# Layered pairwise embedding interactions followed by a three-layer MLP

A Trainium2 kernel in raw Bass, and a series of changes to it. Each change is traced through the code, then its result is given.

The kernel handles the rows in blocks of 128: gpsimd gathers 16 embeddings of width 256 per row into alternating halves of `x_rows`, tensor transposes them into `t_ps`, and scalar copies them to `xt`. Vector and gpsimd form products of field pairs, which tensor contracts with the first layer's weights, and scalar rectifies them before they are summed into the first 16 values of `z_all`. Layers 1 and 2 multiply projected fields `y` by the previous layer's values into the 16 channels of `outer`, and each channel is rectified and summed into `z_all`. Groups of four blocks then pass through the MLP, with a separate tail for the last group. The five engine programs are unrolled and overlap neighbouring blocks, and they are ordered only by counting semaphores, whose thresholds are computed by helpers such as `tile`, `part`, `piece` and `z_count`.

## The inputs

The reference program's inputs, by name, type and shape:

~~~text
dense_ctx: float32 [2048, 16]
ids: int32 [2048, 16]
tbl_0: float32 [1000, 256]
tbl_1: float32 [1250, 256]
tbl_2: float32 [1000, 256]
tbl_3: float32 [12500, 256]
tbl_4: float32 [1000, 256]
tbl_5: float32 [1250, 256]
tbl_6: float32 [1250, 256]
tbl_7: float32 [12500, 256]
tbl_8: float32 [1000, 256]
tbl_9: float32 [12500, 256]
tbl_10: float32 [12500, 256]
tbl_11: float32 [12500, 256]
tbl_12: float32 [1250, 256]
tbl_13: float32 [1250, 256]
tbl_14: float32 [12500, 256]
tbl_15: float32 [1250, 256]
W_top1: float32 [64, 512]
b_top1: float32 [512]
W_top2: float32 [512, 256]
b_top2: float32 [256]
W_top3: float32 [256, 1]
L0_rec_Ws: float32 [3, 16, 256]
L0_rec_bs: float32 [3, 16]
~~~

## The kernel

This version passes the check below.

~~~python
from contextlib import ExitStack
import numpy as np
import concourse.bass as bass
from concourse import mybir
F32 = mybir.dt.float32
I32 = mybir.dt.int32
U32 = mybir.dt.uint32
ALU = mybir.AluOpType
ACT = mybir.ActivationFunctionType
P = 128
NF = 16
E = 256
HALVES = 2
NL = 3
NQ = 4
QF = NF // NQ
GROUPS = 4
GR = P // GROUPS
BANK = 512
BLOCK = QF * QF * P
UNITS = ((1, 0), (2, 0), (2, 1), (3, 0), (3, 1), (3, 2))
NU = len(UNITS)
PARTS = ("u0", "u1", "u2", "sq", "u3", "u4", "u5", "i0", "i1")
PAIRS = (("u0", "u1"), ("u2", "sq"), ("u3", "u4"), ("u5",), ("i0", "i1"))
LAST_PARTS = ("u0", "u1", "u2", "sq", "u3", "i0", "u4", "i1", "u5")
LAST_PAIRS = (("u0", "u1"), ("u2", "sq"), ("u3", "u4"), ("i0", "i1"), ("u5",))
NPARTS, NPAIRS = len(PARTS), len(PAIRS)
TILES = NQ * HALVES
TBANK = {(0, 0): 2, (0, 1): 2, (1, 0): 2, (1, 1): 0, (2, 0): 1, (2, 1): 2, (3, 0): 0, (3, 1): 1}
TFORMER = {(0, 0): (2, 1), (0, 1): (0, 0), (1, 0): (0, 1), (1, 1): (3, 0),
           (2, 0): (3, 1), (2, 1): (1, 0), (3, 0): (1, 1), (3, 1): (2, 0)}
FIRST_TBANK = TBANK | {(0, 0): 0, (0, 1): 1}
FIRST_TFORMER = {(1, 1): (0, 0), (2, 0): (0, 1), (2, 1): (1, 0), (3, 0): (1, 1), (3, 1): (2, 0)}
FIRST_READ = (1, 0)
WARM = {"first": 28, "second": 22, "last": 14, "tail": 10, "end": 8}
PROD_RING = 3
INTRA = 6
VECTOR_INNER = (1,)
PIECES = 2
OP = NF // PIECES
SLICES = 4
TURN = ("feat", "mlp_a", "mlp_b", "yt", "mlp_c")
MLP_SLOTS = ("mlp_a", "mlp_b", "mlp_c")
MLP_GROUP = 4
MLP_STEPS = 7
TAIL_GROUPS = (3, 1)
LAST_OP = 4
TAIL_MOVERS = (("scalar",) * 6 + ("vector",),
               ("scalar", "vector", "scalar", "vector", "scalar", "vector", "scalar"))
VECTOR_SUMS = {(2, 1): 4, (2, 2): 8, (1, 1): 7, (1, 2): 6}
def build(nc, tables, ids, w0t, w12t, bias0, bias12, dense, w1, b1, w2, b2, w3,
          identity, sel0, fold, y_out):
    NB = ids.shape[1] // NF
    H1, H2 = w1.shape[1], w2.shape[2]
    M1, M2 = H1 // P, H2 // P
    KH = w1.shape[0]
    ND = dense.shape[0]
    NT = NB // MLP_GROUP - 1
    LAST = NB - 1
    MC = MLP_GROUP * P
    with ExitStack() as ctx:
        def sb(name, shape, dt=F32):
            return ctx.enter_context(nc.sbuf_tensor(name, shape, dt))
        def ps(name, shape):
            return ctx.enter_context(nc.psum_tensor(name, shape, F32))
        def sem(name):
            return ctx.enter_context(nc.semaphore(name))
        x_rows = sb("x_rows", [P, 2, NF, E])
        xt = sb("xt", [P, 2, HALVES, NF, P])
        sq = sb("sq", [P, HALVES, NF * P])
        prod = sb("prod", [P, PROD_RING, HALVES, BLOCK])
        intra = sb("intra", [P, 2, HALVES, 2, INTRA * P])
        relu0 = sb("relu0", [P, 2, BANK])
        zs_sb = sb("zs_sb", [P, P])
        yt_sb = sb("yt_sb", [P, QF, P])
        z_all = sb("z_all", [P, 2, NL, NF])
        y_last = sb("y_last", [P, QF, GROUPS, 2, NF])
        outer = sb("outer", [P, PIECES, OP, NF * NF])
        feat = sb("feat", [KH, NB * P])
        h1 = sb("h1", [P, M1, MC])
        h2 = sb("h2", [P, M2, MC])
        y_row = sb("y_row", [1, MC])
        zeros = sb("zeros", [P, 1])
        ids_sb = sb("ids_sb", [P, NB * NF], I32)
        w0_sb = sb("w0_sb", [P, HALVES, 2, GR])
        w12_sb = sb("w12_sb", [P, HALVES, GR])
        bias0_sb = sb("bias0_sb", [P, 1])
        bias12_sb = sb("bias12_sb", [P, 2, NF])
        ident = sb("ident", [P, P])
        sel0_sb = sb("sel0_sb", [P, 3, GR])
        fold_sb = sb("fold_sb", [P, NF])
        w1_sb = sb("w1_sb", [KH, H1])
        b1_sb = sb("b1_sb", [P, M1])
        w2_sb = sb("w2_sb", [P, M1, H2])
        b2_sb = sb("b2_sb", [P, M2])
        w3_sb = sb("w3_sb", [P, M2])
        t_ps = ps("t_ps", [P, 3, QF, P])
        z_ps = ps("z_ps", [P, 2, BANK])
        y_ps = ps("y_ps", [P, QF, GROUPS, 2, NF])
        turn_ps = ps("turn_ps", [P, BANK])
        zs_ps = ps("zs_ps", [P, BANK])
        ident_loaded = sem("ident_loaded")
        setup_loaded = sem("setup_loaded")
        ids_first = sem("ids_first")
        ids_loaded = sem("ids_loaded")
        mlp_loaded = sem("mlp_loaded")
        gathered = [[sem(f"gathered{par}{q}") for q in range(NQ)] for par in range(2)]
        transposed = sem("transposed")
        copied = sem("copied")
        squared = sem("squared")
        multiplied = sem("multiplied")
        pool_multiplied = sem("pool_multiplied")
        intra_first = sem("intra_first")
        intra_done = sem("intra_done")
        intra_shared = sem("intra_shared")
        contracted = sem("contracted")
        rectified = sem("rectified")
        summed = sem("summed")
        zs_moved = sem("zs_moved")
        folded = sem("folded")
        z0_moved = sem("z0_moved")
        z_ready = sem("z_ready")
        y_turned = sem("y_turned")
        outer_done = sem("outer_done")
        y_copied = sem("y_copied")
        pool_outer = sem("pool_outer")
        sliced = sem("sliced")
        zeroed = sem("zeroed")
        vector_summed = sem("vector_summed")
        vector_moved = sem("vector_moved")
        turn_ready = sem("turn_ready")
        turn_moved = sem("turn_moved")
        tail_ready = sem("tail_ready")
        tail_moved = sem("tail_moved")
        stored = sem("stored")
        SETUP_LOADS = 6
        MLP_LOADS = 6
        GATHER = 16 * QF
        block = ctx.enter_context(nc.Block())
        def tile(b, q, half):
            return TILES * b + HALVES * q + half
        def pairs_of(b):
            return LAST_PAIRS if b == LAST else PAIRS
        def part(b, name):
            return NPARTS * b + (LAST_PARTS if b == LAST else PARTS).index(name)
        def tbank(b, q, half):
            return (FIRST_TBANK if b == 0 else TBANK)[q, half]
        def copies(b, q, half):
            return tile(b, q, 1 - half if (b, q) == (0, FIRST_READ[0]) else half) + 1
        def weights_of(names):
            return 1 if "sq" in names else 3 - len(names) if len(names) == 1 else 0
        def pair_no(b, k):
            return NPAIRS * b + k
        def product(b, u, half):
            return HALVES * (NU * b + u) + half
        def last_unit():
            return x_rows[:, (LAST - 1) % 2, :, :].rearrange("p (h f) e -> p h (f e)", h=HALVES)
        def unit_part(m):
            return part(m // NU, f"u{m % NU}")
        def vector_sums(b, layer):
            return VECTOR_SUMS.get((NB - b, layer), 0)
        def z_count(b, layer):
            n = 2 * NF * b + NF * layer
            return n - vector_count(b, layer)
        def vector_count(b, layer):
            return sum(n for (back, at), n in VECTOR_SUMS.items() if (NB - back, at) <= (b, layer))
        def slices(b, layer):
            return 0 if (b, layer) == (LAST - 1, 2) else SLICES
        def op(b):
            return LAST_OP if b == LAST else OP
        def piece(b, layer, o):
            return 2 * PIECES * b + NF // op(b) * (layer - 1) + o // op(b)
        def mlp_slot(frame, kind):
            t, at = divmod(frame - MLP_GROUP - 1, MLP_GROUP)
            s = MLP_SLOTS.index(kind)
            if t < 0 or frame > LAST:
                return None
            if kind == "mlp_c":
                done = t if frame == LAST else t - 1
                return (done, M1 + M2, range(M2)) if done >= 0 and (at == 0 or frame == LAST) else None
            if at < 2:
                return t, 2 * at + s, range(1)
            if frame == LAST:
                return t, M1 + s, range(M1)
            return t, M1 + at - 2, range(M1 // 2 * s, M1 // 2 * (s + 1))
        def ends_step(frame, kind):
            at = mlp_slot(frame, kind)
            return at is not None and at[2].stop in (1, M2 if at[1] == M1 + M2 else M1)
        def has_turn(frame, kind):
            if kind == "feat":
                return 0 <= frame - 2 < NB
            if kind in MLP_SLOTS:
                return ends_step(frame, kind)
            return frame < NB
        def turn(frame, kind):
            before = sum(has_turn(f, k) for f in range(frame) for k in TURN)
            return before + sum(has_turn(frame, k) for k in TURN[:TURN.index(kind)])
        def mlp_turn(t, i):
            for frame in range(NB):
                for kind in MLP_SLOTS:
                    if ends_step(frame, kind) and mlp_slot(frame, kind)[:2] == (t, i):
                        return turn(frame, kind)
        def tail_moves(g, i, engine):
            return sum(TAIL_MOVERS[at // MLP_STEPS][at % MLP_STEPS] == engine for at in range(MLP_STEPS * g + i))
        def wait_tail_moved(waiter, g, i):
            engine = TAIL_MOVERS[g][i]
            moved = {"scalar": tail_moved, "vector": vector_moved}[engine]
            waiter.wait_ge(moved, tail_moves(g, i + 1, engine))
        def tail_bank(g, i):
            lo, hi = tail_columns(g)
            n = hi - lo
            if i == M1 + M2:
                at = 0 if g == 0 else MC - n
                return t_ps[0:1, 2, :, :].rearrange("p f s -> p (f s)")[:, at:at + n]
            if g == 0 and i < 3:
                return t_ps[:, i, :, :].rearrange("p f s -> p (f s)")[:, 0:n]
            if g == 0:
                return (z_ps[:, 0, 0:n], z_ps[:, 1, 0:n], zs_ps[:, 0:n])[i - 3]
            if i < 2:
                return t_ps[:, i, :, :].rearrange("p f s -> p (f s)")[:, 0:n]
            return (z_ps[:, 0, 0:n], z_ps[:, 1, 0:n], zs_ps[:, 0:n], turn_ps[:, 0:n])[i - 2]
        def tail_columns(g):
            first = sum(TAIL_GROUPS[:g]) * P
            return first, first + TAIL_GROUPS[g] * P
        @block.sync
        def _(sp):
            sp.dma_start(ids_sb[:, 0:NF], ids[:, 0:NF]).then_inc(ids_first, 16)
            sp.dma_start(ident[:, :], identity).then_inc(ident_loaded, 16)
            sp.wait_ge(gathered[0][0], GATHER)
            sp.dma_start(ids_sb[:, NF:], ids[:, NF:]).then_inc(ids_loaded, 16)
            sp.dma_start(w0_sb[:, :, :, :], w0t).then_inc(setup_loaded, 16)
            sp.dma_start(bias0_sb[:, :], bias0).then_inc(setup_loaded, 16)
            sp.dma_start(sel0_sb[:, :, :], sel0).then_inc(setup_loaded, 16)
            sp.dma_start(w12_sb[:, :, :], w12t).then_inc(setup_loaded, 16)
            sp.dma_start(bias12_sb[:, :, :], bias12).then_inc(setup_loaded, 16)
            sp.dma_start(fold_sb[:, :], fold).then_inc(setup_loaded, 16)
            sp.wait_ge(gathered[0][NQ - 1], GATHER)
            sp.dma_start(feat[KH - ND:KH, :], dense).then_inc(mlp_loaded, 16)
            sp.dma_start(w1_sb[:, :], w1).then_inc(mlp_loaded, 16)
            sp.dma_start(b1_sb[:, :], b1).then_inc(mlp_loaded, 16)
            sp.dma_start(w2_sb[:, :, :], w2).then_inc(mlp_loaded, 16)
            sp.dma_start(b2_sb[:, :], b2).then_inc(mlp_loaded, 16)
            sp.dma_start(w3_sb[:, :], w3).then_inc(mlp_loaded, 16)
            for t in range(NT):
                sp.wait_ge(turn_moved, mlp_turn(t, MLP_STEPS - 1) + 1)
                sp.dma_start(y_out[:, t * MC:(t + 1) * MC], y_row[:, :]).then_inc(stored, 16)
            for g in range(len(TAIL_GROUPS)):
                lo, hi = tail_columns(g)
                wait_tail_moved(sp, g, MLP_STEPS - 1)
                sp.dma_start(y_out[:, NT * MC + lo:NT * MC + hi], y_row[:, lo:hi]).then_inc(stored, 16)
            sp.wait_ge(stored, 16 * (NT + len(TAIL_GROUPS)))
        @block.gpsimd
        def _(pool):
            def gather(b, first, last):
                if not b < NB:
                    return
                par = b % 2
                for f in range(first, last):
                    if b >= 2 and (f == first or f % QF == 0):
                        pool.wait_ge(transposed, tile(b - 2, f // QF, 1) + 1)
                    pool.indirect_dma_start(
                        out=x_rows[:, par, f, :], out_offset=None, in_=tables[f],
                        in_offset=bass.IndirectOffsetOnAxis(ap=ids_sb[:, NF * b + f:NF * b + f + 1].bitcast(U32), axis=0),
                    ).then_inc(gathered[par][f // QF], 16)
            def inner_pairs(b, pair, apart):
                pool.wait_ge(copied, tile(b, 2 * pair + 1, 1) + 1)
                pool.wait_ge(contracted, part(b - 1, f"i{pair}") + 1)
                x = xt[:, b % 2, :, 2 * pair * QF:(2 * pair + 2) * QF, :].rearrange("p h (q i) s -> p h q (i s)", i=QF)
                q = 1 if pair == 0 and b in VECTOR_INNER else 0
                for d in apart:
                    at = sum(QF - nearer for nearer in range(1, d)) * P
                    n = (QF - d) * P
                    pool.tensor_tensor(intra[:, pair, :, q:, at:at + n], x[:, :, q:, 0:n],
                                       x[:, :, q:, d * P:d * P + n], ALU.mult).then_inc(intra_done, 1)
            def multiply_last_unit(half):
                q, r = UNITS[NU - 1]
                pool.wait_ge(copied, tile(LAST, q, half) + 1)
                pool.wait_ge(transposed, tile(LAST - 1, NQ - 1, 1) + 1)
                pool.tensor_tensor(
                    last_unit()[:, half, :].rearrange("p (f g s) -> p f g s", f=QF, g=QF),
                    xt[:, LAST % 2, half, q * QF:(q + 1) * QF, :].unsqueeze(2).to_broadcast([P, QF, QF, P]),
                    xt[:, LAST % 2, half, r * QF:(r + 1) * QF, :].unsqueeze(1).to_broadcast([P, QF, QF, P]),
                    ALU.mult).then_inc(pool_multiplied, 1)
            def outer_last(layer):
                if layer == 1:
                    pool.wait_ge(y_copied, 1)
                    pool.wait_ge(z0_moved, NB)
                pool.wait_ge(z_ready, z_count(LAST, layer - 1))
                pool.wait_ge(vector_summed, vector_count(LAST, layer - 1))
                y = y_last[:, :, :, layer - 1, :].rearrange("p f c o -> p (f c) o")
                out = outer[:, :, :, :].rearrange("p k i (f g) -> p f (k i) g", f=NF)
                for g in range(NF - SLICES, NF):
                    pool.tensor_scalar(out[:, :, :, g], y, z_all[:, LAST % 2, layer - 1, g:g + 1], None,
                                       ALU.mult).then_inc(pool_outer, 1)
            pool.wait_ge(ids_first, 16)
            gather(0, 0, NF)
            pool.wait_ge(ids_loaded, 16)
            gather(1, 0, NF)
            gather(2, 0, QF)
            for b in range(1, NB):
                inner_pairs(b, 0, (1,))
                gather(b + 1, QF, 2 * QF)
                inner_pairs(b, 0, (2, 3))
                gather(b + 1, 2 * QF, 3 * QF)
                inner_pairs(b, 1, (1,))
                gather(b + 1, 3 * QF, NF)
                inner_pairs(b, 1, (2, 3))
                gather(b + 2, 0, QF)
            multiply_last_unit(0)
            multiply_last_unit(1)
            outer_last(1)
            outer_last(2)
        @block.vector
        def _(dve):
            def multiply(b, u):
                q, r = UNITS[u]
                par = b % 2
                m = NU * b + u
                for half in range(HALVES):
                    if (b, q, half) == (0, *FIRST_READ):
                        dve.wait_ge(transposed, tile(b, q, half) + 1)
                    else:
                        dve.wait_ge(copied, copies(b, q, half))
                    if half == 0 and m >= PROD_RING:
                        dve.wait_ge(contracted, unit_part(m - PROD_RING) + 1)
                    dve.tensor_tensor(
                        prod[:, m % PROD_RING, half, :].rearrange("p (f g s) -> p f g s", f=QF, g=QF),
                        t_ps[:, tbank(b, q, half), :, :].unsqueeze(2).to_broadcast([P, QF, QF, P]),
                        xt[:, par, half, r * QF:(r + 1) * QF, :].unsqueeze(1).to_broadcast([P, QF, QF, P]),
                        ALU.mult).then_inc(multiplied, 1)
            def inner_pairs_first(q):
                dve.wait_ge(copied, tile(0, q, 1) + 1)
                x = xt[:, 0, :, q * QF:(q + 1) * QF, :].rearrange("p h i s -> p h (i s)")
                at = 0
                for d in (1, 2, 3):
                    n = (QF - d) * P
                    dve.tensor_tensor(intra[:, q // 2, :, q % 2, at:at + n], x[:, :, 0:n], x[:, :, d * P:d * P + n],
                                      ALU.mult).then_inc(intra_first, 1)
                    at += n
            def inner_pairs_shared(b):
                if b not in VECTOR_INNER:
                    return
                dve.wait_ge(copied, tile(b, 0, 1) + 1)
                dve.wait_ge(contracted, part(b - 1, "i0") + 1)
                x = xt[:, b % 2, :, 0:QF, :].rearrange("p h i s -> p h (i s)")
                at = 0
                for d in (1, 2, 3):
                    n = (QF - d) * P
                    dve.tensor_tensor(intra[:, 0, :, 0, at:at + n], x[:, :, 0:n], x[:, :, d * P:d * P + n],
                                      ALU.mult).then_inc(intra_shared, 1)
                    at += n
            def outer_piece(b, layer, o):
                if not 0 <= b < NB:
                    return
                n = op(b)
                m = NF - slices(b, layer)
                if m < NF and b < LAST:
                    dve.wait_ge(sliced, SLICES * (2 * b + layer))
                else:
                    if layer == 1:
                        dve.wait_ge(z0_moved, b + 1)
                        dve.wait_ge(y_turned, b + 1)
                        if b == LAST:
                            dve.wait_ge(y_copied, 1)
                    dve.wait_ge(z_ready, z_count(b, layer - 1))
                    dve.wait_ge(vector_summed, vector_count(b, layer - 1))
                y = y_ps[:, :, :, layer - 1, o:o + n].rearrange("p f c o -> p o (f c)")
                dve.tensor_tensor(
                    outer[:, o // OP, o % OP:o % OP + n, :].rearrange("p o (f g) -> p o f g", f=NF)[:, :, :, 0:m],
                    y.unsqueeze(3).to_broadcast([P, n, NF, m]),
                    z_all[:, b % 2, layer - 1, 0:m].unsqueeze(1).unsqueeze(1).to_broadcast([P, n, NF, m]),
                    ALU.mult).then_inc(outer_done, 1)
            def outer_pieces(b, layer):
                for o in range(0, NF, op(b)):
                    outer_piece(b, layer, o)
            def vector_sum(b, layer, first, last):
                dve.wait_ge(zeroed, 1)
                for o in range(first, last):
                    dve.wait_ge(outer_done, piece(b, layer, o) + 1)
                    if b == LAST:
                        dve.wait_ge(pool_outer, SLICES * layer)
                    dve.scalar_tensor_tensor(
                        outer[:, o // OP, o % OP, :], outer[:, o // OP, o % OP, :],
                        bias12_sb[:, layer - 1, o:o + 1], zeros[:, :].to_broadcast([P, NF * NF]), ALU.add, ALU.max,
                        accum_out=z_all[:, b % 2, layer, o:o + 1]).then_inc(vector_summed, 1)
            def tail_vector_move(g, i):
                lo, hi = tail_columns(g)
                src = tail_bank(g, i)
                dve.wait_ge(tail_ready, MLP_STEPS * g + i + 1)
                if i == M1 + M2:
                    dve.wait_ge(stored, 16 * NT)
                    dve.tensor_copy(y_row[:, lo:hi], src).then_inc(vector_moved, 1)
                    return
                out, bias = (h1[:, i, lo:hi], b1_sb[:, i:i + 1]) if i < M1 else (h2[:, i - M1, lo:hi], b2_sb[:, i - M1:i - M1 + 1])
                dve.tensor_scalar(out, src, bias, 0.0, ALU.add, ALU.max).then_inc(vector_moved, 1)
            dve.memset(zeros[:, :], 0.0).then_inc(zeroed, 1)
            for frame in range(LAST):
                b = frame
                if b == 0:
                    inner_pairs_first(0)
                multiply(b, 0)
                if b == 0:
                    inner_pairs_first(1)
                multiply(b, 1)
                multiply(b, 2)
                if b == 0:
                    inner_pairs_first(2)
                outer_pieces(b - 1, 1)
                multiply(b, 3)
                multiply(b, 4)
                multiply(b, 5)
                if b == 0:
                    inner_pairs_first(3)
                inner_pairs_shared(b)
                outer_pieces(b - 1, 2)
            multiply(LAST, 0)
            multiply(LAST, 1)
            multiply(LAST, 2)
            multiply(LAST, 3)
            outer_pieces(LAST - 1, 1)
            multiply(LAST, 4)
            vector_sum(LAST - 1, 1, 12, 16)
            outer_pieces(LAST - 1, 2)
            vector_sum(LAST - 1, 2, 8, 16)
            outer_pieces(LAST, 1)
            vector_sum(LAST, 1, 9, 16)
            outer_pieces(LAST, 2)
            vector_sum(LAST, 2, 10, 16)
            tail_vector_move(0, 6)
            tail_vector_move(1, 1)
            tail_vector_move(1, 3)
            tail_vector_move(1, 5)
        @block.scalar
        def _(act):
            def copy_tile(b, q, half):
                if not b < NB:
                    return
                act.wait_ge(transposed, tile(b, q, half) + 1)
                if (b, q, half) == (0, *FIRST_READ):
                    act.wait_ge(multiplied, product(b, 0, half) + 1)
                if (q, half) == (0, 0) and b >= 2:
                    act.wait_ge(multiplied, product(b - 1, 0, 0))
                    act.wait_ge(turn_ready, turn(b - 2, "yt") + 1)
                    if b == 2:
                        act.wait_ge(intra_first, 3 * NQ)
                    else:
                        act.wait_ge(intra_done, INTRA * (b - 2))
                    if b - 2 in VECTOR_INNER:
                        act.wait_ge(intra_shared, 3 * (VECTOR_INNER.index(b - 2) + 1))
                act.activation(xt[:, b % 2, half, q * QF:(q + 1) * QF, :], t_ps[:, tbank(b, q, half), :, :],
                               ACT.Copy).then_inc(copied, 1)
            def square(b, half):
                if half == 0:
                    act.wait_ge(copied, tile(b, 3, 1) + 1)
                    if b > 0:
                        act.wait_ge(contracted, part(b - 1, "sq") + 1)
                act.activation(sq[:, half, :], xt[:, b % 2, half, :, :].rearrange("p f s -> p (f s)"),
                               ACT.Square).then_inc(squared, 1)
            def rectify(b, k):
                if not 0 <= b < NB:
                    return
                m = pair_no(b, k)
                act.wait_ge(contracted, part(b, pairs_of(b)[k][-1]) + 1)
                if m >= 2:
                    act.wait_ge(summed, m - 1)
                n = INTRA * 2 // GROUPS * P if pairs_of(b)[k][0] == "i0" else BANK
                act.activation(relu0[:, m % 2, 0:n], z_ps[:, m % 2, 0:n], ACT.Relu,
                               bias=bias0_sb[:, :]).then_inc(rectified, 1)
            def move_zs(b):
                if not 0 <= b < NB:
                    return
                act.wait_ge(summed, pair_no(b, NPAIRS - 1) + 1)
                act.activation(zs_sb[:, :], zs_ps[:, 0:P], ACT.Copy).then_inc(zs_moved, 1)
            def move_z0(b):
                if not 0 <= b < NB:
                    return
                act.wait_ge(folded, b + 1)
                act.activation(z_all[:, b % 2, 0, :], zs_ps[:, P:P + NF], ACT.Copy).then_inc(z0_moved, 1)
            def move_yt(b):
                if not b < NB:
                    return
                act.wait_ge(turn_ready, turn(b, "yt") + 1)
                act.activation(yt_sb[:, :, :].rearrange("p f s -> p (f s)"), turn_ps[:, :],
                               ACT.Copy).then_inc(turn_moved, 1)
            def slice_outer(b, layer):
                if b < 0 or slices(b, layer) == 0:
                    return
                if layer == 1:
                    act.wait_ge(z0_moved, b + 1)
                    act.wait_ge(y_turned, b + 1)
                if layer == 2 or b > 0:
                    act.wait_ge(z_ready, z_count(b, layer - 1))
                y = y_ps[:, :, :, layer - 1, :].rearrange("p f c o -> p o (f c)")
                out = outer[:, :, :, :].rearrange("p k i (f g) -> p (k i) f g", f=NF)
                for g in range(NF - SLICES, NF):
                    act.activation(out[:, :, :, g], y, ACT.Copy,
                                   scale=z_all[:, b % 2, layer - 1, g:g + 1]).then_inc(sliced, 1)
            def sum_outer(b, layer, first, last):
                if not 0 <= b < NB:
                    return
                for o in range(first, min(last, NF - vector_sums(b, layer))):
                    if o == first or o % op(b) == 0:
                        act.wait_ge(outer_done, piece(b, layer, o) + 1)
                        if b == LAST:
                            act.wait_ge(pool_outer, SLICES * layer)
                    act.activation(outer[:, o // OP, o % OP, :], outer[:, o // OP, o % OP, :], ACT.Relu,
                                   bias=bias12_sb[:, layer - 1, o:o + 1],
                                   accum_out=z_all[:, b % 2, layer, o:o + 1]).then_inc(z_ready, 1)
            def move_feat(b):
                if not 0 <= b < NB:
                    return
                act.wait_ge(turn_ready, turn(b + 2, "feat") + 1)
                act.activation(feat[0:NL * NF, b * P:(b + 1) * P], turn_ps[0:NL * NF, 0:P],
                               ACT.Copy).then_inc(turn_moved, 1)
            def copy_y_last():
                act.wait_ge(y_turned, NB)
                act.activation(y_last[:, :, :, :, :], y_ps[:, :, :, :, :], ACT.Copy).then_inc(y_copied, 1)
            def mlp_move(t, i):
                act.wait_ge(turn_ready, mlp_turn(t, i) + 1)
                if t == 0 and i == 0:
                    act.wait_ge(mlp_loaded, 16 * MLP_LOADS)
                if i < M1:
                    act.activation(h1[:, i, :], turn_ps[:, :], ACT.Relu,
                                   bias=b1_sb[:, i:i + 1]).then_inc(turn_moved, 1)
                elif i < M1 + M2:
                    act.activation(h2[:, i - M1, :], turn_ps[:, :], ACT.Relu,
                                   bias=b2_sb[:, i - M1:i - M1 + 1]).then_inc(turn_moved, 1)
                else:
                    if t > 0:
                        act.wait_ge(stored, 16 * t)
                    act.activation(y_row[:, :], turn_ps[0:1, :], ACT.Copy).then_inc(turn_moved, 1)
            def tail_move(g, i):
                lo, hi = tail_columns(g)
                src = tail_bank(g, i)
                act.wait_ge(tail_ready, MLP_STEPS * g + i + 1)
                if i < M1:
                    act.activation(h1[:, i, lo:hi], src, ACT.Relu,
                                   bias=b1_sb[:, i:i + 1]).then_inc(tail_moved, 1)
                elif i < M1 + M2:
                    act.activation(h2[:, i - M1, lo:hi], src, ACT.Relu,
                                   bias=b2_sb[:, i - M1:i - M1 + 1]).then_inc(tail_moved, 1)
                else:
                    act.activation(y_row[:, lo:hi], src, ACT.Copy).then_inc(tail_moved, 1)
            def mlp_in(frame, kind):
                if ends_step(frame, kind):
                    mlp_move(*mlp_slot(frame, kind)[:2])
            for q, half in ((0, 0), (0, 1), (1, 1), (1, 0), (2, 0)):
                copy_tile(0, q, half)
            act.wait_ge(setup_loaded, 16 * SETUP_LOADS)
            for frame in range(LAST):
                b = frame
                sum_outer(b - 2, 2, OP // 2, OP)
                copy_tile(b, 2, 1)
                rectify(b - 1, 4)
                sum_outer(b - 2, 2, OP, OP + OP // 2)
                move_zs(b - 1)
                sum_outer(b - 2, 2, OP + OP // 2, NF)
                move_z0(b - 1)
                copy_tile(b, 3, 0)
                slice_outer(b - 1, 1)
                copy_tile(b, 3, 1)
                rectify(b, 0)
                move_feat(b - 2)
                square(b, 0)
                square(b, 1)
                mlp_in(frame, "mlp_a")
                sum_outer(b - 1, 1, 0, OP // 2)
                copy_tile(b + 1, 0, 0)
                sum_outer(b - 1, 1, OP // 2, OP)
                mlp_in(frame, "mlp_b")
                sum_outer(b - 1, 1, OP, OP + OP // 2)
                sum_outer(b - 1, 1, OP + OP // 2, NF)
                copy_tile(b + 1, 0, 1)
                slice_outer(b - 1, 2)
                rectify(b, 1)
                rectify(b, 2)
                copy_tile(b + 1, 1, 0)
                copy_tile(b + 1, 1, 1)
                move_yt(b)
                sum_outer(b - 1, 2, 0, OP // 2)
                rectify(b, 3)
                mlp_in(frame, "mlp_c")
                copy_tile(b + 1, 2, 0)
            sum_outer(LAST - 2, 2, 4, 8)
            copy_tile(LAST, 2, 1)
            sum_outer(LAST - 2, 2, 8, 12)
            rectify(LAST - 1, 4)
            sum_outer(LAST - 2, 2, 12, 16)
            copy_tile(LAST, 3, 0)
            move_zs(LAST - 1)
            move_feat(LAST - 2)
            rectify(LAST, 0)
            copy_tile(LAST, 3, 1)
            move_z0(LAST - 1)
            square(LAST, 0)
            square(LAST, 1)
            slice_outer(LAST - 1, 1)
            mlp_in(LAST, "mlp_a")
            rectify(LAST, 1)
            sum_outer(LAST - 1, 1, 0, 4)
            sum_outer(LAST - 1, 1, 4, 8)
            sum_outer(LAST - 1, 1, 8, 12)
            mlp_in(LAST, "mlp_b")
            rectify(LAST, 2)
            rectify(LAST, 3)
            sum_outer(LAST - 1, 1, 12, 16)
            sum_outer(LAST - 1, 2, 0, 4)
            rectify(LAST, 4)
            move_yt(LAST)
            move_zs(LAST)
            sum_outer(LAST - 1, 2, 4, 8)
            copy_y_last()
            move_z0(LAST)
            mlp_in(LAST, "mlp_c")
            move_feat(LAST - 1)
            sum_outer(LAST, 1, 0, 2)
            sum_outer(LAST, 1, 2, 4)
            sum_outer(LAST, 1, 4, 6)
            sum_outer(LAST, 1, 6, 8)
            tail_move(0, 0)
            sum_outer(LAST, 1, 8, 10)
            tail_move(0, 1)
            tail_move(0, 2)
            tail_move(0, 3)
            sum_outer(LAST, 2, 0, 2)
            sum_outer(LAST, 2, 2, 4)
            sum_outer(LAST, 2, 4, 6)
            sum_outer(LAST, 2, 6, 8)
            sum_outer(LAST, 2, 8, 10)
            tail_move(0, 4)
            tail_move(0, 5)
            move_feat(LAST)
            tail_move(1, 0)
            tail_move(1, 2)
            tail_move(1, 4)
            tail_move(1, 6)
        @block.tensor
        def _(pe):
            def transpose_tile(b, q, half):
                if not b < NB:
                    return
                par = b % 2
                if half == 0:
                    pe.wait_ge(gathered[par][q], GATHER * (b // 2 + 1))
                fq, fhalf = FIRST_TFORMER.get((q, half), (NQ, 0)) if b == 0 else TFORMER[q, half]
                fb = b if (fq, fhalf) < (q, half) else b - 1
                if fb >= 0:
                    pe.wait_ge(copied, copies(fb, fq, fhalf))
                    if fq > 0:
                        pe.wait_ge(multiplied, product(fb, UNITS.index((fq, fq - 1)), fhalf) + 1)
                for i in range(QF):
                    mm = pe.transpose(t_ps[:, tbank(b, q, half), i, :],
                                      x_rows[:, par, q * QF + i, half * P:(half + 1) * P], ident[:, :])
                mm.then_inc(transposed, 1)
            def contract(b, name):
                if not 0 <= b < NB:
                    return
                pairs = pairs_of(b)
                k = next(i for i, names in enumerate(pairs) if name in names)
                slot = pairs[k].index(name)
                m = pair_no(b, k)
                if slot == 0 and m >= 2:
                    pe.wait_ge(rectified, m - 1)
                if name[0] == "i":
                    pair = int(name[1])
                    if b == 0:
                        pe.wait_ge(intra_first, 3 * 2 * (pair + 1))
                    else:
                        pe.wait_ge(intra_done, INTRA * (b - 1) + 3 * (pair + 1))
                    if pair == 0 and b in VECTOR_INNER:
                        pe.wait_ge(intra_shared, 3 * (VECTOR_INNER.index(b) + 1))
                    src = intra[:, pair, :, :, :].rearrange("p h q n -> p h (q n)")
                elif name == "sq":
                    pe.wait_ge(squared, HALVES * (b + 1))
                    src = sq
                elif (b, name) == (LAST, f"u{NU - 1}"):
                    pe.wait_ge(pool_multiplied, 1)
                    src = last_unit()
                else:
                    u = int(name[1])
                    pe.wait_ge(multiplied, product(b, u, 1) + 1)
                    src = prod[:, (NU * b + u) % PROD_RING, :, :]
                n = src.shape[2] // GROUPS
                for half in range(HALVES):
                    if half == 1 and (b, name) == (LAST, f"u{NU - 1}"):
                        pe.wait_ge(pool_multiplied, HALVES)
                    for j in range(GROUPS):
                        mm = pe.matmul(z_ps[j * GR:(j + 1) * GR, m % 2, 0:n], w0_sb[:, half, slot, :],
                                       src[:, half, j * n:(j + 1) * n],
                                       start=(slot == 0 and half == 0),
                                       stop=(slot == len(pairs[k]) - 1 and half == HALVES - 1))
                mm.then_inc(contracted, 1)
            def sum_pairs(b, k):
                if not 0 <= b < NB:
                    return
                m = pair_no(b, k)
                pe.wait_ge(rectified, m + 1)
                if k == 0 and b > 0:
                    pe.wait_ge(z0_moved, b)
                n = INTRA * 2 // GROUPS if pairs_of(b)[k][0] == "i0" else GROUPS
                for c in range(n):
                    mm = pe.matmul(zs_ps[c * GR:(c + 1) * GR, 0:P], sel0_sb[:, weights_of(pairs_of(b)[k]), :],
                                   relu0[:, m % 2, c * P:(c + 1) * P],
                                   start=(k == 0), stop=(k == NPAIRS - 1), skip_group_check=True)
                mm.then_inc(summed, 1)
            def fold_z0(b):
                if not 0 <= b < NB:
                    return
                pe.wait_ge(zs_moved, b + 1)
                pe.matmul(zs_ps[:, P:P + NF], zs_sb[:, :], fold_sb[:, :], start=True, stop=True).then_inc(folded, 1)
            def form_yt(b):
                if not b < NB:
                    return
                pe.wait_ge(turn_moved, turn(b, "yt"))
                pe.wait_ge(copied, tile(b, 3, 1) + 1)
                for half in range(HALVES):
                    for c in range(GROUPS):
                        mm = pe.matmul(turn_ps[c * GR:(c + 1) * GR, :], w12_sb[:, half, :],
                                       xt[:, b % 2, half, c * QF:(c + 1) * QF, :],
                                       start=(half == 0), stop=(half == HALVES - 1))
                mm.then_inc(turn_ready, 1)
            def turn_y(b):
                if not 0 <= b < NB:
                    return
                pe.wait_ge(turn_moved, turn(b, "yt") + 1)
                if b > 0:
                    pe.wait_ge(outer_done, piece(b - 1, 2, NF - 1) + 1)
                for f in range(QF):
                    mm = pe.transpose(y_ps[:, f, :, :, :].rearrange("p c l o -> p (c l o)"), yt_sb[:, f, :],
                                      ident[:, :])
                mm.then_inc(y_turned, 1)
            def form_feat(b):
                if not 0 <= b < NB:
                    return
                pe.wait_ge(turn_moved, turn(b + 2, "feat"))
                pe.wait_ge(z_ready, z_count(b, 2))
                if vector_sums(b, 2) > 0:
                    pe.wait_ge(vector_summed, vector_count(b, 2))
                pe.transpose(turn_ps[0:NL * NF, 0:P], z_all[:, b % 2, :, :].rearrange("p l o -> p (l o)"),
                             ident[:, :]).then_inc(turn_ready, 1)
            def mlp(t, i, ks):
                pe.wait_ge(turn_moved, mlp_turn(t, i))
                if t == 0 and i == 0:
                    pe.wait_ge(mlp_loaded, 16 * MLP_LOADS)
                if i < M1:
                    mm = pe.matmul(turn_ps[:, :], w1_sb[:, i * P:(i + 1) * P], feat[:, t * MC:(t + 1) * MC],
                                   start=True, stop=True)
                elif i < M1 + M2:
                    for k in ks:
                        mm = pe.matmul(turn_ps[:, :], w2_sb[:, k, (i - M1) * P:(i - M1 + 1) * P], h1[:, k, :],
                                       start=(k == 0), stop=(k == M1 - 1))
                else:
                    for k in range(M2):
                        mm = pe.matmul(turn_ps[0:1, :], w3_sb[:, k:k + 1], h2[:, k, :],
                                       start=(k == 0), stop=(k == M2 - 1))
                if i in (M1, M1 + 1) and ks.stop < M1:
                    return
                mm.then_inc(turn_ready, 1)
            def tail_h1(g, i):
                lo, hi = tail_columns(g)
                if i == 0:
                    pe.wait_ge(turn_moved, turn(LAST + 1 + g, "feat") + 1)
                if g == 0 and i == 0:
                    pe.wait_ge(multiplied, product(LAST, NU - 1, 0))
                    pe.wait_ge(rectified, pair_no(LAST, NPAIRS - 1) + 1)
                if g == 1 and i == M1 - 1:
                    wait_tail_moved(pe, 0, M1)
                pe.matmul(tail_bank(g, i), w1_sb[:, i * P:(i + 1) * P], feat[:, NT * MC + lo:NT * MC + hi],
                          start=True, stop=True).then_inc(tail_ready, 1)
            def tail_h2(g, k):
                lo, hi = tail_columns(g)
                wait_tail_moved(pe, g, k)
                if k == 0:
                    if g == 0:
                        pe.wait_ge(z0_moved, LAST + 1)
                    else:
                        wait_tail_moved(pe, 0, M1 + 1)
                for m in range(M2):
                    mm = pe.matmul(tail_bank(g, M1 + m), w2_sb[:, k, m * P:(m + 1) * P], h1[:, k, lo:hi],
                                   start=(k == 0), stop=(k == M1 - 1))
                    if k == M1 - 1:
                        mm.then_inc(tail_ready, 1)
            def tail_y(g):
                lo, hi = tail_columns(g)
                for k in range(M2):
                    wait_tail_moved(pe, g, M1 + k)
                    mm = pe.matmul(tail_bank(g, M1 + M2), w3_sb[:, k:k + 1], h2[:, k, lo:hi],
                                   start=(k == 0), stop=(k == M2 - 1))
                mm.then_inc(tail_ready, 1)
            def mlp_in(frame, kind):
                at = mlp_slot(frame, kind)
                if at is not None:
                    mlp(*at)
            def keep_warm(when):
                out = t_ps[:, 0, 0, :] if when == "last" else turn_ps[:, 0:P] if when == "end" else zs_ps[:, 0:P]
                for _ in range(WARM[when]):
                    pe.transpose(out, ident[:, :], ident[:, :])
            pe.wait_ge(ident_loaded, 16)
            keep_warm("first")
            transpose_tile(0, 0, 0)
            transpose_tile(0, 0, 1)
            keep_warm("second")
            transpose_tile(0, 1, 0)
            transpose_tile(0, 1, 1)
            transpose_tile(0, 2, 0)
            pe.wait_ge(setup_loaded, 16 * SETUP_LOADS)
            for frame in range(LAST):
                b = frame
                transpose_tile(b, 2, 1)
                contract(b - 1, "i1")
                contract(b, "u0")
                sum_pairs(b - 1, 4)
                transpose_tile(b, 3, 0)
                turn_y(b - 1)
                fold_z0(b - 1)
                contract(b, "u1")
                form_feat(b - 2)
                transpose_tile(b, 3, 1)
                contract(b, "u2")
                mlp_in(frame, "mlp_a")
                transpose_tile(b + 1, 0, 0)
                mlp_in(frame, "mlp_b")
                contract(b, "sq")
                transpose_tile(b + 1, 0, 1)
                contract(b, "u3")
                form_yt(b)
                contract(b, "u4")
                transpose_tile(b + 1, 1, 0)
                transpose_tile(b + 1, 1, 1)
                sum_pairs(b, 0)
                sum_pairs(b, 1)
                contract(b, "u5")
                contract(b, "i0")
                mlp_in(frame, "mlp_c")
                transpose_tile(b + 1, 2, 0)
                sum_pairs(b, 2)
                sum_pairs(b, 3)
            turn_y(LAST - 1)
            transpose_tile(LAST, 2, 1)
            transpose_tile(LAST, 3, 0)
            contract(LAST - 1, "i1")
            contract(LAST, "u0")
            sum_pairs(LAST - 1, 4)
            contract(LAST, "u1")
            form_feat(LAST - 2)
            fold_z0(LAST - 1)
            transpose_tile(LAST, 3, 1)
            mlp_in(LAST, "mlp_a")
            contract(LAST, "u2")
            contract(LAST, "sq")
            contract(LAST, "u3")
            contract(LAST, "i0")
            mlp_in(LAST, "mlp_b")
            sum_pairs(LAST, 0)
            sum_pairs(LAST, 1)
            contract(LAST, "u4")
            contract(LAST, "i1")
            contract(LAST, "u5")
            sum_pairs(LAST, 2)
            form_yt(LAST)
            sum_pairs(LAST, 3)
            keep_warm("last")
            sum_pairs(LAST, 4)
            fold_z0(LAST)
            turn_y(LAST)
            mlp_in(LAST, "mlp_c")
            form_feat(LAST - 1)
            keep_warm("tail")
            tail_h1(0, 0)
            tail_h1(0, 1)
            tail_h1(0, 2)
            tail_h1(0, 3)
            tail_h2(0, 0)
            tail_h2(0, 1)
            tail_h2(0, 2)
            tail_h2(0, 3)
            keep_warm("end")
            form_feat(LAST)
            tail_y(0)
            tail_h1(1, 0)
            tail_h1(1, 1)
            tail_h1(1, 2)
            tail_h1(1, 3)
            tail_h2(1, 0)
            tail_h2(1, 1)
            tail_h2(1, 2)
            tail_h2(1, 3)
            tail_y(1)
def kernel(**inputs):
    import concourse.bacc as bacc
    from concourse.bass_utils import run_bass_kernel_spmd as run
    a = {k: np.asarray(v) for k, v in inputs.items()}
    n = a["ids"].shape[0]
    nb = n // P
    ws = a["L0_rec_Ws"]
    bs = a["L0_rec_bs"]
    kh = a["W_top1"].shape[0]
    w0t = np.zeros((P, HALVES, 2, 2, NF), np.float32)
    bias0 = np.zeros((GROUPS, 2, NF), np.float32)
    bias0[:] = bs[0]
    bias12 = np.zeros((P, 2, NF), np.float32)
    bias12[:] = bs[1:]
    sel0 = np.zeros((GROUPS, 2, NF, 3, GR), np.float32)
    fold = np.zeros((GROUPS, 2, NF, NF), np.float32)
    for u in range(2):
        w0t[:, :, u, u, :] = ws[0].T.reshape(HALVES, P, NF).transpose(1, 0, 2)
    for o in range(NF):
        sel0[:, 0, o, :, o] = 2.0
        sel0[:, 1, o, 0, o] = 2.0
        sel0[:, 1, o, 1, o] = 1.0
        fold[:, 0, o, o] = 1.0
    arrays = {f"tbl_{f}": a[f"tbl_{f}"] for f in range(NF)}
    arrays |= {
        "ids": a["ids"].reshape(nb, P, NF).transpose(1, 0, 2).reshape(P, nb * NF),
        "w0t": w0t.reshape(P, HALVES, 2, GR),
        "w12t": ws[1:].transpose(2, 0, 1).reshape(HALVES, P, GR).transpose(1, 0, 2),
        "bias0": bias0.reshape(P, 1),
        "bias12": bias12,
        "dense": a["dense_ctx"].T,
        "w1": a["W_top1"],
        "b1": a["b_top1"].reshape(-1, P).T,
        "w2": a["W_top2"].reshape(-1, P, a["W_top2"].shape[1]).transpose(1, 0, 2),
        "b2": a["b_top2"].reshape(-1, P).T,
        "w3": a["W_top3"].reshape(-1, P).T,
        "identity": np.eye(P, dtype=np.float32),
        "sel0": sel0.reshape(P, 3, GR),
        "fold": fold.reshape(P, NF),
    }
    arrays = {k: np.ascontiguousarray(v) for k, v in arrays.items()}
    nc = bacc.Bacc("TRN2", target_bir_lowering=False, num_devices=1)
    args = [nc.dram_tensor(f"in_{k}", v.shape, mybir.dt.from_np(v.dtype), kind="ExternalInput").ap()
            for k, v in arrays.items()]
    out = nc.dram_tensor("out_y", (1, n), F32, kind="ExternalOutput").ap()
    build(nc, args[:NF], *args[NF:], out)
    r = run(nc, [{f"in_{k}": v for k, v in arrays.items()}], core_ids=[0])
    return r.results[0]["out_y"].reshape(n, 1)
~~~

## The check

Each version is built for the chip and then run in the instruction-level simulator with its race detector on. The run must end, and the outputs must be finite and agree with the reference within bounds. A version can fail by a data race (a PSUM bank conflict among them), a semaphore race, a deadlock, NaN or inf, wrong values, a read of memory that it has not written, or a refusal by the build. The simulator fills memory that was never written with NaN and refuses most reads of bytes that still belong to an earlier tile.

## Change 1, to the kernel above

~~~diff
--- before.py
+++ after.py
@@ -74,13 +74,13 @@
         zs_sb = sb("zs_sb", [P, P])
         yt_sb = sb("yt_sb", [P, QF, P])
         z_all = sb("z_all", [P, 2, NL, NF])
-        y_last = sb("y_last", [P, QF, GROUPS, 2, NF])
+        y_last = sb("y_last", [P, QF, GROUPS, 2, LAST_OP])
         outer = sb("outer", [P, PIECES, OP, NF * NF])
         feat = sb("feat", [KH, NB * P])
         h1 = sb("h1", [P, M1, MC])
         h2 = sb("h2", [P, M2, MC])
         y_row = sb("y_row", [1, MC])
-        zeros = sb("zeros", [P, 1])
+        zeros = sb("zeros", [P, NF * NF])
         ids_sb = sb("ids_sb", [P, NB * NF], I32)
         w0_sb = sb("w0_sb", [P, HALVES, 2, GR])
         w12_sb = sb("w12_sb", [P, HALVES, GR])
@@ -165,11 +165,13 @@
         def vector_count(b, layer):
             return sum(n for (back, at), n in VECTOR_SUMS.items() if (NB - back, at) <= (b, layer))
         def slices(b, layer):
-            return 0 if (b, layer) == (LAST - 1, 2) else SLICES
+            return SLICES if (b, layer) < (LAST - 1, 2) else 0
         def op(b):
             return LAST_OP if b == LAST else OP
+        def vector_channels(b):
+            return NF - LAST_OP if b == LAST else NF
         def piece(b, layer, o):
-            return 2 * PIECES * b + NF // op(b) * (layer - 1) + o // op(b)
+            return 2 * PIECES * b + vector_channels(b) // op(b) * (layer - 1) + o // op(b)
         def mlp_slot(frame, kind):
             t, at = divmod(frame - MLP_GROUP - 1, MLP_GROUP)
             s = MLP_SLOTS.index(kind)
@@ -287,15 +289,28 @@
                     pool.wait_ge(z0_moved, NB)
                 pool.wait_ge(z_ready, z_count(LAST, layer - 1))
                 pool.wait_ge(vector_summed, vector_count(LAST, layer - 1))
-                y = y_last[:, :, :, layer - 1, :].rearrange("p f c o -> p (f c) o")
-                out = outer[:, :, :, :].rearrange("p k i (f g) -> p f (k i) g", f=NF)
-                for g in range(NF - SLICES, NF):
-                    pool.tensor_scalar(out[:, :, :, g], y, z_all[:, LAST % 2, layer - 1, g:g + 1], None,
-                                       ALU.mult).then_inc(pool_outer, 1)
+                o = NF - LAST_OP
+                y = y_last[:, :, :, layer - 1, :].rearrange("p f c o -> p o (f c)")
+                pool.tensor_tensor(
+                    outer[:, o // OP, o % OP:o % OP + LAST_OP, :].rearrange("p o (f g) -> p o f g", f=NF),
+                    y.unsqueeze(3).to_broadcast([P, LAST_OP, NF, NF]),
+                    z_all[:, LAST % 2, layer - 1, :].unsqueeze(1).unsqueeze(1).to_broadcast([P, LAST_OP, NF, NF]),
+                    ALU.mult).then_inc(pool_outer, 1)
             pool.wait_ge(ids_first, 16)
-            gather(0, 0, NF)
+            gather(0, 0, 2 * QF)
+            gather(0, 2 * QF, 3 * QF)
+            pool.wait_ge(transposed, tile(0, 1, 1) + 1)
+            gather(0, 3 * QF, NF)
+            pool.wait_ge(transposed, tile(0, 2, 1) + 1)
             pool.wait_ge(ids_loaded, 16)
-            gather(1, 0, NF)
+            gather(1, 0, QF)
+            pool.wait_ge(transposed, tile(0, 3, 0) + 1)
+            gather(1, QF, 2 * QF)
+            pool.wait_ge(transposed, tile(0, 3, 1) + 1)
+            gather(1, 2 * QF, 3 * QF)
+            pool.wait_ge(contracted, part(0, "u2") + 1)
+            gather(1, 3 * QF, NF)
+            pool.wait_ge(transposed, tile(1, 0, 1) + 1)
             gather(2, 0, QF)
             for b in range(1, NB):
                 inner_pairs(b, 0, (1,))
@@ -371,17 +386,18 @@
                     z_all[:, b % 2, layer - 1, 0:m].unsqueeze(1).unsqueeze(1).to_broadcast([P, n, NF, m]),
                     ALU.mult).then_inc(outer_done, 1)
             def outer_pieces(b, layer):
-                for o in range(0, NF, op(b)):
+                for o in range(0, vector_channels(b), op(b)):
                     outer_piece(b, layer, o)
             def vector_sum(b, layer, first, last):
                 dve.wait_ge(zeroed, 1)
                 for o in range(first, last):
-                    dve.wait_ge(outer_done, piece(b, layer, o) + 1)
-                    if b == LAST:
-                        dve.wait_ge(pool_outer, SLICES * layer)
+                    if o < vector_channels(b):
+                        dve.wait_ge(outer_done, piece(b, layer, o) + 1)
+                    else:
+                        dve.wait_ge(pool_outer, layer)
                     dve.scalar_tensor_tensor(
                         outer[:, o // OP, o % OP, :], outer[:, o // OP, o % OP, :],
-                        bias12_sb[:, layer - 1, o:o + 1], zeros[:, :].to_broadcast([P, NF * NF]), ALU.add, ALU.max,
+                        bias12_sb[:, layer - 1, o:o + 1], zeros[:, :], ALU.add, ALU.max,
                         accum_out=z_all[:, b % 2, layer, o:o + 1]).then_inc(vector_summed, 1)
             def tail_vector_move(g, i):
                 lo, hi = tail_columns(g)
@@ -501,8 +517,6 @@
                 for o in range(first, min(last, NF - vector_sums(b, layer))):
                     if o == first or o % op(b) == 0:
                         act.wait_ge(outer_done, piece(b, layer, o) + 1)
-                        if b == LAST:
-                            act.wait_ge(pool_outer, SLICES * layer)
                     act.activation(outer[:, o // OP, o % OP, :], outer[:, o // OP, o % OP, :], ACT.Relu,
                                    bias=bias12_sb[:, layer - 1, o:o + 1],
                                    accum_out=z_all[:, b % 2, layer, o:o + 1]).then_inc(z_ready, 1)
@@ -514,7 +528,7 @@
                                ACT.Copy).then_inc(turn_moved, 1)
             def copy_y_last():
                 act.wait_ge(y_turned, NB)
-                act.activation(y_last[:, :, :, :, :], y_ps[:, :, :, :, :], ACT.Copy).then_inc(y_copied, 1)
+                act.activation(y_last[:, :, :, :, :], y_ps[:, :, :, :, NF - LAST_OP:NF], ACT.Copy).then_inc(y_copied, 1)
             def mlp_move(t, i):
                 act.wait_ge(turn_ready, mlp_turn(t, i) + 1)
                 if t == 0 and i == 0:
~~~

The change gives the last four `outer` channels of the final block to one gpsimd `tensor_tensor` per layer, widens `zeros`, shrinks `y_last`, and paces the early gathers with waits. Two things are to be checked: whether every gpsimd wait on `transposed` and `contracted` can be met by the gathers already issued, and whether each reader of those `outer` channels waits for the matching `pool_outer` count.

`gather(0, 0, 2 * QF)` and `gather(0, 2 * QF, 3 * QF)` issue quarters 0 to 2 of block 0 before the wait for `tile(0, 1, 1) + 1` = 4, whose tiles use quarters 0 and 1. Quarter 3 goes out before the wait for 6, which uses quarters 0 to 2, and so before those for 7 and 8. `part(0, "u2") + 1` = 3 contractions use block 0 alone. `tile(1, 0, 1) + 1` = 10 adds quarter 0 of block 1, already issued by `gather(1, 0, QF)`. Every wait follows the gathers it needs.

For block `LAST`, `outer_last` fills channels 12 to 15 with one increment per layer, so `pool_outer` reads 1, then 2. `vector_sum` waits for `layer` from channel `vector_channels(LAST)` = 12 on. `sum_outer` stops below channel 9 in layer 1 and 10 in layer 2, where `outer_done` covers the vector writes. Before layer 2 overwrites, `outer_last` awaits `vector_summed` at 4 + 8 + 7 = 19, past every layer-1 read of those four channels. `y_last` frees 1536 bytes per partition; `zeros` takes 1020 more.

Verdict: it passes the check.

Result: the version passed the check.

## Change 2, on top of change 1

~~~diff
--- before.py
+++ after.py
@@ -297,20 +297,9 @@
                     z_all[:, LAST % 2, layer - 1, :].unsqueeze(1).unsqueeze(1).to_broadcast([P, LAST_OP, NF, NF]),
                     ALU.mult).then_inc(pool_outer, 1)
             pool.wait_ge(ids_first, 16)
-            gather(0, 0, 2 * QF)
-            gather(0, 2 * QF, 3 * QF)
-            pool.wait_ge(transposed, tile(0, 1, 1) + 1)
-            gather(0, 3 * QF, NF)
-            pool.wait_ge(transposed, tile(0, 2, 1) + 1)
+            gather(0, 0, NF)
             pool.wait_ge(ids_loaded, 16)
-            gather(1, 0, QF)
-            pool.wait_ge(transposed, tile(0, 3, 0) + 1)
-            gather(1, QF, 2 * QF)
-            pool.wait_ge(transposed, tile(0, 3, 1) + 1)
-            gather(1, 2 * QF, 3 * QF)
-            pool.wait_ge(contracted, part(0, "u2") + 1)
-            gather(1, 3 * QF, NF)
-            pool.wait_ge(transposed, tile(1, 0, 1) + 1)
+            gather(1, 0, NF)
             gather(2, 0, QF)
             for b in range(1, NB):
                 inner_pairs(b, 0, (1,))
@@ -369,7 +358,7 @@
                     return
                 n = op(b)
                 m = NF - slices(b, layer)
-                if m < NF and b < LAST:
+                if m < NF:
                     dve.wait_ge(sliced, SLICES * (2 * b + layer))
                 else:
                     if layer == 1:
~~~

The change issues the gathers of the first two blocks without the intermediate waits and drops `b < LAST` from the test in `outer_piece`. Two things are to be checked: whether no early gather overwrites `x_rows` data that a transpose still needs, and whether `outer_piece` for block `LAST` still waits for `z0_moved`, `y_turned`, `y_copied`, `z_ready` and `vector_summed`.

`par = b % 2` puts block 0 in half 0 of `x_rows` and block 1 in half 1, and neither half holds earlier rows. The first reuse is `gather(2, 0, QF)`, which writes fields 0 to 3 of half 0. With `b >= 2` and `f == first`, it waits for `transposed` at `tile(0, 0, 1) + 1` = 2. The Trainium skill (TensorE: Matmul & The Clock Gate) states that a transpose is a matmul and that matmuls complete in program order, so 2 means that both tiles of quarter 0 of block 0 have been read. Later gathers in the loop carry the same wait for their own quarter. `ids_loaded` still precedes `gather(1, 0, NF)`.

`slices` returns `SLICES` only for `(b, layer) < (LAST - 1, 2)`, so both layers of block `LAST` have 0 slices and `m` is 16. `if m < NF:` is false, and `outer_piece` takes the `else` branch. There layer 1 waits for `z0_moved`, `y_turned` and `y_copied`, and both layers wait for `z_ready` and `vector_summed`. Layers with four slices take the `sliced` branch under either test.

Verdict: it passes the check.

Result: the version passed the check.

## Change 3, on top of change 2

~~~diff
--- before.py
+++ after.py
@@ -506,6 +506,8 @@
                 for o in range(first, min(last, NF - vector_sums(b, layer))):
                     if o == first or o % op(b) == 0:
                         act.wait_ge(outer_done, piece(b, layer, o) + 1)
+                        if b == LAST:
+                            act.wait_ge(pool_outer, SLICES * layer)
                     act.activation(outer[:, o // OP, o % OP, :], outer[:, o // OP, o % OP, :], ACT.Relu,
                                    bias=bias12_sb[:, layer - 1, o:o + 1],
                                    accum_out=z_all[:, b % 2, layer, o:o + 1]).then_inc(z_ready, 1)
~~~

The change makes the scalar engine's `sum_outer` wait, for block `LAST`, until `pool_outer` reaches `SLICES * layer`. Two things are to be checked: whether the increments that `outer_last` makes to `pool_outer` reach that value for each layer, and whether nothing `outer_last` waits for, such as `y_copied`, `z0_moved` or `z_ready`, comes only after the blocked `sum_outer` in the scalar stream.

`outer_last` issues one `tensor_tensor` per layer with `.then_inc(pool_outer, 1)` and runs for layers 1 and 2, so `pool_outer` can only reach 2. The new line asks for `SLICES * layer`, which is 4 in layer 1 and 8 in layer 2. Neither count is ever produced.

`copy_y_last()`, `move_z0(LAST)` and every scalar sum of block `LAST - 1` stand ahead of `sum_outer(LAST, 1, 0, 2)` in the scalar stream, and the twelve vector sums of that block stand ahead of `outer_pieces(LAST, 1)` in the vector stream. `outer_last(1)` therefore gets `y_copied`, `z0_moved`, `z_ready` and `vector_summed`, and raises `pool_outer` to 1. `outer_last(2)` then waits for `z_ready` at `z_count(LAST, 1)` = 32·`LAST` − 3, while the earlier sums give 32·`LAST` − 12. The missing nine are channels 0 to 8 of `sum_outer(LAST, 1, ...)`.

Scalar halts at channel 0 with `pool_outer` at 1 against 4. The Trainium skill (PSUM — Partial Sum Buffer) calls its queue strict FIFO, so the other eight sums stay behind it. Gpsimd waits for those nine, and vector waits for the same count in `outer_pieces(LAST, 2)`. The circle is closed, and layer 2's threshold of 8 is never met with.

Verdict: it deadlocks.

Result: the version deadlocked.

~~~text
DeadlockException: Deadlock detected!
simulate(): machine quiescent with 9 timeline(s) still parked — deadlock:
  Core 0: ACT waits for PL, PL waits for ACT.
  Core 0: ACT is stuck at I-3378 (Activation, kernel.py:511): pool_outer (Sem131) is 1 and must be >= 4. PL I-1131 (TensorTensor, kernel.py:294) would add 1, but comes 1 instruction after I-1130, where PL is stuck. What has yet to be added would bring it only to 2.
  Core 0: PL is stuck at I-1130 (EventSemaphore, just before kernel.py:294): z_ready (Sem127) is 468 and must be >= 477. ACT I-3378 (Activation, kernel.py:511) would add 1, but ACT is stuck at it; 18 more instructions would add to it.
[cut]
~~~

## Change 4, on top of change 1

~~~diff
--- before.py
+++ after.py
@@ -369,7 +369,7 @@
                     return
                 n = op(b)
                 m = NF - slices(b, layer)
-                if m < NF and b < LAST:
+                if m < NF:
                     dve.wait_ge(sliced, SLICES * (2 * b + layer))
                 else:
                     if layer == 1:
@@ -517,6 +517,8 @@
                 for o in range(first, min(last, NF - vector_sums(b, layer))):
                     if o == first or o % op(b) == 0:
                         act.wait_ge(outer_done, piece(b, layer, o) + 1)
+                        if b == LAST:
+                            act.wait_ge(pool_outer, SLICES * layer)
                     act.activation(outer[:, o // OP, o % OP, :], outer[:, o // OP, o % OP, :], ACT.Relu,
                                    bias=bias12_sb[:, layer - 1, o:o + 1],
                                    accum_out=z_all[:, b % 2, layer, o:o + 1]).then_inc(z_ready, 1)
~~~

The change drops `b < LAST` from the test in `outer_piece` and adds to `sum_outer`, for block `LAST`, a wait on `pool_outer` for `SLICES * layer`. Two things are to be checked: whether `outer_piece` for block `LAST` still takes the branch holding its `y_copied` and `z_ready` waits, and whether `pool_outer` reaches the awaited value in each layer.

`slices` gives `SLICES` only when `(b, layer) < (LAST - 1, 2)`. Both layers of block `LAST` get 0, so `m` is `NF` and `if m < NF:` is false. `outer_piece` stays in the `else` branch, with `y_copied` in layer 1 and `z_ready` and `vector_summed` in both layers. The shorter test selects the same branch for every block.

`pool_outer` is raised only in `outer_last`, once per layer, to 1 and then 2. The added wait in `sum_outer` asks for 4 in layer 1. Scalar reaches `sum_outer(LAST, 1, 0, 2)` after `copy_y_last()` and `move_z0(LAST)`, so `outer_last(1)` can run and leaves `pool_outer` at 1. Scalar stops there, before the first layer-1 sum.

`outer_last(2)` needs `z_ready` at `z_count(LAST, 1)`, which exceeds `z_count(LAST, 0)` by 16 − 7 = 9. All nine increments come from the halted scalar sums of channels 0 to 8. Gpsimd thus waits for scalar and scalar for gpsimd, whose one remaining increment would bring the count only to 2. Vector stops on the same `z_ready` count in `outer_pieces(LAST, 2)`, so the kernel never ends.

Verdict: it deadlocks.

Result: the version deadlocked.

~~~text
DeadlockException: Deadlock detected!
simulate(): machine quiescent with 9 timeline(s) still parked — deadlock:
  Core 0: ACT waits for PL, PL waits for ACT.
  Core 0: ACT is stuck at I-3384 (Activation, kernel.py:522): pool_outer (Sem131) is 1 and must be >= 4. PL I-1137 (TensorTensor, kernel.py:294) would add 1, but comes 1 instruction after I-1136, where PL is stuck. What has yet to be added would bring it only to 2.
  Core 0: PL is stuck at I-1136 (EventSemaphore, just before kernel.py:294): z_ready (Sem127) is 468 and must be >= 477. ACT I-3384 (Activation, kernel.py:522) would add 1, but ACT is stuck at it; 18 more instructions would add to it.
[cut]
~~~
